# A change to a kernel

A Trainium2 kernel in Tile. Each change is traced through the code before it is run; then its result is given, and at the end why.

## The inputs

From the reference program:

~~~python
kernel_name = 'mk_gnn_ffn_d4_gnn_r32_202eb6'
~~~

The reference program's inputs, by name, type and shape:

~~~text
x: float32 [3125, 256]
src: int32 [50000]
dst: int32 [50000]
L0_gnn_W: float32 [256, 256]
L0_gnn_att_src: float32 [4, 64]
L0_gnn_att_dst: float32 [4, 64]
L0_gnn_bias: float32 [256]
L0_ffn_router_w: float32 [8, 256]
L0_ffn_w1: float32 [8, 256, 256]
L0_ffn_b1: float32 [8, 256]
L0_ffn_w2: float32 [8, 256, 256]
L0_ffn_b2: float32 [8, 256]
L1_gnn_W1: float32 [256, 256]
L1_gnn_a1_src: float32 [4, 64]
L1_gnn_a1_dst: float32 [4, 64]
L1_gnn_W2: float32 [256, 256]
L1_gnn_a2_src: float32 [1, 256]
L1_gnn_a2_dst: float32 [1, 256]
L1_ffn_U_i: float32 [256, 256]
L1_ffn_V_i: float32 [256, 256]
L1_ffn_b_i: float32 [256]
L1_ffn_U_f: float32 [256, 256]
L1_ffn_V_f: float32 [256, 256]
L1_ffn_b_f: float32 [256]
L1_ffn_U_c: float32 [256, 256]
L1_ffn_V_c: float32 [256, 256]
L1_ffn_b_c: float32 [256]
L1_ffn_U_o: float32 [256, 256]
L1_ffn_V_o: float32 [256, 256]
L1_ffn_b_o: float32 [256]
L2_gnn_W1: float32 [256, 256]
L2_gnn_b1: float32 [256]
L2_gnn_W2: float32 [256, 256]
L2_gnn_b2: float32 [256]
L2_gnn_W3: float32 [256, 256]
L2_gnn_b3: float32 [256]
L2_ffn_Wr: float32 [256, 8]
L2_ffn_br: float32 [8]
L2_ffn_ln_g: float32 [8, 256]
L2_ffn_ln_b: float32 [8, 256]
L2_ffn_W1: float32 [8, 256, 1024]
L2_ffn_b1: float32 [8, 1024]
L2_ffn_W2: float32 [8, 1024, 256]
L2_ffn_b2: float32 [8, 256]
L3_gnn_W: float32 [256, 256]
L3_ffn_Wg: float32 [256, 8]
L3_ffn_bg: float32 [8]
L3_ffn_W1: float32 [8, 256, 512]
L3_ffn_b1: float32 [8, 512]
L3_ffn_W2: float32 [8, 512, 256]
L3_ffn_b2: float32 [8, 256]
~~~

## The kernel

This version passes the check below. Parts that the changes do not touch are left out, as marked.

~~~python
from contextlib import ExitStack
import concourse.bass as bass
import concourse.tile as tile
from concourse import mybir
from concourse.ap import dram_disjoint_views
from concourse._compat import with_exitstack
from concourse.masks import make_identity
F32 = mybir.dt.float32
I32 = mybir.dt.int32
BF16 = mybir.dt.bfloat16
FP16 = mybir.dt.float16
AF = mybir.ActivationFunctionType
ALU = mybir.AluOpType
AX = mybir.AxisListType
PSUM = bass.MemoryType.PSUM
DRAM = bass.MemoryType.DRAM
P = 128
N = 3125
NT = 25
NP = NT * P
LAST = N - (NT - 1) * P
D = 256
KD = D // P
NH, HC = 4, 64
E = 8
EP, ET = 125, 400
DUMP = NP * NP
GRP = 5
# ... lines 29 to 35 stand in the diff
BEHIND = 22
RUNS = -(-(EP * ET // RUN + 1 + (MANY - 1) * (P // RUN)) // 16) * 16
EACH = NP + P
FOUR = 4
SLOTS = (2 * N + E * (P - 1)) // P
PE_ONLY, SP_ONLY = (mybir.EngineType.PE,), (mybir.EngineType.SP,)
GROUPS, CHUNK = 2, 49
ROUNDS = 5
SKIP = 20
TOL = 2.0**-16
EPS = 1e-5
NEG = -1.0e30
TINY = 1e-25
def spans(width):
    return [(t, min(width, NT - t)) for t in range(0, NT, width)]
def even_spans(width):
    count = -(-NT // width)
    cuts = [-(-NT * i // count) for i in range(count + 1)]
    return [(a, b - a) for a, b in zip(cuts, cuts[1:])]
class Net:
    def __init__(self, ctx, tc, w, out):
        self.tc, self.nc, self.w, self.out = tc, tc.nc, w, out
        nc = tc.nc
        const = ctx.enter_context(tc.tile_pool(name="const", bufs=1))
        dram = ctx.enter_context(tc.tile_pool(name="dram", bufs=1, space=DRAM))
        self.x = const.tile([P, NT, D], F32, name="x")
        self.ident = const.tile([P, P], F32, name="ident")
        make_identity(nc, self.ident)
        self.ones = const.tile([P, P], F32, name="ones")
        nc.vector.memset(self.ones, 1.0)
        self.expo = const.tile([P, NT], F32, name="expo")
        nc.vector.memset(self.expo, -0.5)
        self.flags = const.tile([1, 6], F32, name="flags")
        nc.vector.memset(self.flags, 0.0)
        self.deg = const.tile([P, NT], F32, name="deg")
        self.real = const.tile([P, NT], F32, name="real")
        nc.vector.memset(self.real, 1.0)
        nc.vector.tensor_reduce(self.real[:, NT - 1 :], self.ident[:, 0:LAST], AX.X, ALU.add)
        self.slots = dram.tile([E * EACH, D + 1], F32, name="slots")
        self.results = dram.tile([2 * NP + SLOTS * P, D], F32, name="results")
        self.after = const.tile([P, P], F32, name="after")
        nc.gpsimd.affine_select(
            out=self.after, in_=self.ones, compare_op=ALU.is_gt, fill=0.0, base=0,
            pattern=[[1, P]], channel_multiplier=-1,
        )
        self.from_ = const.tile([P, GROUPED, MANY], I32, name="from")
        self.within = const.tile([P, GROUPED, MANY], F32, name="within")
        self.places = const.tile([P, GROUP], F32, name="places")
        nc.gpsimd.iota(
            self.places, pattern=[[1, GROUP]], base=0, channel_multiplier=0,
            allow_small_or_imprecise_dtypes=True,
        )
        self.rows = [dram.tile([NP, D], F32, name=f"rows{i}") for i in range(4)]
        self.ct = dram.tile([DUMP + P, 1], F32, name="ct")
        self.slot_views = dram_disjoint_views(self.slots, 8)
        self.result_views = dram_disjoint_views(self.results, 4)
        self.ctm = self.ct[0:DUMP, :].rearrange("(t p d) o -> p t (d o)", p=P, d=NP)
    def pool(self, ctx, name, bufs, **kw):
        if "space" not in kw:
            kw["reuse_waits"] = "tile"
        return ctx.enter_context(self.tc.tile_pool(name=name, bufs=bufs, **kw))
    def load(self, pool, name, shape, rearrange=None, **kw):
        t = pool.tile(shape, F32, name=name)
        src = self.w[name]
        self.nc.sync.dma_start(t, src.rearrange(rearrange, **kw) if rearrange else src)
        return t
    def load_matrix(self, pool, name, cols):
        return self.load(pool, name, [P, KD, cols], "(k p) o -> p k o", p=P)
    def load_row(self, pool, name, cols):
        t = pool.tile([P, cols], F32, name=name)
        self.nc.sync.dma_start(t, self.w[name].to_broadcast([P, cols]))
        return t
    def load_x(self):
        nc, xin = self.nc, self.w["x"]
        nc.vector.memset(self.x[:, NT - 1, :], 0.0)
        full = (NT - 1) * P
        for t0 in range(0, NT - 1, 6):
            rows = xin[t0 * P : (t0 + 6) * P, :]
            nc.sync.dma_start(self.x[:, t0 : t0 + 6, :], rows.rearrange("(t p) d -> p t d", p=P))
        nc.sync.dma_start(self.x[:LAST, NT - 1, :], xin[full:N, :])
    def store_x(self, t0, n):
        nc = self.nc
        whole = min(n, NT - 1 - t0)
        if whole > 0:
            rows = self.out[t0 * P : (t0 + whole) * P, :]
            nc.sync.dma_start(
                rows.rearrange("(t p) d -> p t d", p=P), self.x[:, t0 : t0 + whole, :]
# ... lines 123 to 146 left out
    def normed(self, dst, src, stats, t):
        mean, rstd = stats(t)
        self.nc.vector.tensor_scalar(
            dst, src[:, t, :], mean, rstd, op0=ALU.subtract, op1=ALU.mult
# ... lines 151 to 168 left out
    def edges_by_window(self, ctx, c, keep):
# ... lines 170 to 173 left out
        picks = c.tile([EP, ET // PICK], I32, name="picks")
# ... lines 175 to 177 left out
        runs = dram.tile([RUNS, 2 * P], I32, name="runs")
# ... lines 179 to 181 left out
        def number(name, pattern, rows=P, to=None, channel=0):
            shape = [rows] + [size for step, size in pattern]
# ... lines 184 to 188 left out
            if to is None:
                return t
            short = to.tile(shape, FP16, name=name + "s")
            nc.vector.tensor_copy(short, t)
            return short
        starts = number("starts", [[WIN, 2 * HALF]])
        base = number("base", [[WIN * HALF, 2]], HALF, channel=WIN)
        base32 = number("basegroup", [[0, 1]], GROUPED, channel=GROUP)
        nc.vector.tensor_scalar(base32, base32, float(APART * P), None, op0=ALU.add)
        self.keys3 = number("keys3", [[1, NT * WIN], [0, TILES]], to=keep)
        self.keys6 = number("keys6", [[1, P], [0, 2 * TILES]], to=keep)
        self.rows32 = number("rows32", [[1, 2 * WIN], [0, 2 * TILES]], to=keep)
# ... lines 201 to 206 left out
        nc.vector.tensor_tensor(
            below, pickf.unsqueeze(1).to_broadcast(three),
            starts[:EP, :].unsqueeze(2).to_broadcast(three), op=ALU.is_lt,
        )
        some = c.tile([EP, 2 * HALF], F32, name="some")
        nc.vector.tensor_reduce(some, below, AX.X, ALU.add)
        row = c.tile([HALF, 3], I32, name="row")
        first = c.tile([HALF, 3], F32, name="first")
        nc.vector.memset(first, 0.0)
# ... lines 216 to 221 left out
        two = GROUP // WIN
# ... lines 223 to 226 left out
        for m, cut in ((HALF, slice(0, 2)), (GROUPED, slice(2, 3))):
            nc.vector.tensor_scalar(
                first[:m, cut], ps[:m, cut], float(PICK), float(-PICK),
                op0=ALU.mult, op1=ALU.add,
            )
        nc.vector.tensor_scalar(first, first, 0.0, None, op0=ALU.max)
        nc.vector.tensor_copy(row, first)
        nc.vector.tensor_scalar(row, row, RUN.bit_length() - 1, None, op0=ALU.logical_shift_right)
        rows = c.tile([HALF, 3, MANY], I32, name="rows")
        for j in range(MANY):
            nc.vector.tensor_scalar(
                rows[:, :, j], row, float(j * P // RUN), None, op0=ALU.add
            )
        return runs, rows, (base, base32), psum
    def edges_by_column(self, c, keep, after, runs, rows, bases, psum):
        nc = self.nc
        raw = c.tile([HALF, 2, CAP, 2], I32, name="raw")
        raw32 = c.tile([GROUPED, MANY * P, 2], I32, name="rawgroup")
        with self.tc.issue_after(self.last_pow):
# ... lines 246 to 252 left out
            for j in range(MANY):
# ... lines 254 to 263 left out
    def numbers_by_group(self, c, keep, raw, base, psum):
        nc = self.nc
        sides = [GROUPED, MANY * P]
# ... lines 267 to 274 left out
        nc.vector.scalar_tensor_tensor(
            inside, rel, float(GROUP), inside, op0=ALU.is_lt, op1=ALU.mult
        )
        self.found = keep.tile([GROUPED, 1], F32, name="found")
        nc.vector.tensor_reduce(self.found, inside, AX.X, ALU.add)
        nc.vector.scalar_tensor_tensor(rel, rel, 1.0, inside, op0=ALU.add, op1=ALU.mult)
        nc.vector.tensor_scalar(rel, rel, -1.0, None, op0=ALU.add)
        for of, to in ((source, self.from_), (rel, self.within)):
            pt = psum.tile([P, 512], F32, name="tabp")
            for j in range(MANY):
# ... lines 285 to 288 left out
            nc.vector.tensor_copy(
                to, pt[:, : MANY * GROUPED].rearrange("p (j w) -> p w j", w=GROUPED)
            )
    def numbers_by_column(self, c, keep, raw, base, psum):
        nc = self.nc
        sides = [HALF, 2, CAP]
        part = c.tile(sides, I32, name="part")
# ... lines 296 to 309 left out
        nc.vector.scalar_tensor_tensor(
            inside, rel, float(WIN), inside, op0=ALU.is_lt, op1=ALU.mult
        )
        key = c.tile(sides, F32, name="key")
        nc.vector.scalar_tensor_tensor(key, high, float(WIN), rel, op0=ALU.mult, op1=ALU.add)
        for t in (key, rel):
            nc.vector.scalar_tensor_tensor(t, t, 1.0, inside, op0=ALU.add, op1=ALU.mult)
            nc.vector.tensor_scalar(t, t, -1.0, None, op0=ALU.add)
        turned = []
        for name, of in (("relt", rel), ("lowt", low), ("keyt", key)):
            to = keep.tile([P, 2 * HALF, TILES], FP16, name=name)
            for i in range(2):
# ... lines 322 to 327 left out
                nc.scalar.copy(
                    to[:, i * HALF : (i + 1) * HALF, :],
                    pt[:, : TILES * HALF].rearrange("p (j w) -> p w j", w=HALF),
                )
            turned.append(to)
        self.relt, self.lowt, self.keyt = turned
    def count_degrees(self, ctx, c):
        nc = self.nc
        relt = self.relt
        one = self.pool(ctx, "tabdeg", 1, space=PSUM)
        odd = relt.rearrange("p (q two) j -> p q two j", two=2)[:, :, 1, :]
        out = c.tile([P, HALF, TILES], FP16, name="outside")
        nc.vector.tensor_scalar(out, odd, 0.0, float(WIN), op0=ALU.is_ge, op1=ALU.mult)
        nc.vector.tensor_add(odd, odd, out)
        pd = one.tile([P, 512], F32, name="pd")
# ... lines 343 to 358 left out
        def sums():
            nc.vector.tensor_scalar(self.deg, pd[:, :NT], 1.0, None, op0=ALU.add)
            matched = c.tile([P, 2], F32, name="matched")
            nc.vector.tensor_reduce(matched[:, 0:1], pd[:, :NT], AX.X, ALU.add)
            nc.vector.tensor_reduce(matched[:, 1:2], pd[:, APART:NT], AX.X, ALU.add)
            pm = one.tile([P, 512], F32, name="pm")
# ... lines 365 to 372 left out
            nc.vector.tensor_scalar(
                self.flags[:, 0:1], pm[:1, :1], -1.0, float(EP * ET), op0=ALU.mult, op1=ALU.add
# ... lines 375 to 380 left out
    def on_all_partitions(self, to, col, psum):
        nc = self.nc
        for t0, n in spans(4):
# ... lines 384 to 389 left out
            nc.scalar.copy(to[:, t0 * P : (t0 + n) * P], pr[:, : n * P])
    def table(self, keep):
        nc = self.nc
        with ExitStack() as ctx:
# ... lines 394 to 400 left out
            block = 3 * P // WIN
            for w0 in range(0, 2 * HALF, block):
                n = min(block, 2 * HALF - w0)
                cols = out.tile([P, NT, block * WIN], F32, name="cols")
# ... lines 405 to 445 left out
    def build_table(self):
        nc = self.nc
        with ExitStack() as ctx:
# ... lines 449 to 451 left out
            si = c.tile([EP, ET], I32, name="si")
            di = c.tile([EP, ET], I32, name="di")
            nc.sync.dma_start(si, self.w["src"].rearrange("(p t) -> p t", t=ET))
            nc.sync.dma_start(di, self.w["dst"].rearrange("(p t) -> p t", t=ET))
            before = c.tile([P, P], F32, name="before")
# ... lines 457 to 470 left out
            nc.vector.scalar_tensor_tensor(key, sf, float(NP), df, op0=ALU.mult, op1=ALU.add)
            self.degrees(ctx, c, wk, di)
            cnt = c.tile([EP, ET], F32, name="cnt")
            prior = c.tile([EP, ET], F32, name="prior")
            idx = c.tile([EP, ET], I32, name="idx")
            block = 40
            for t0 in range(0, ET, 4):
# ... lines 478 to 485 left out
                mine = key[:, four].unsqueeze(2).to_broadcast([EP, 4, EP])
                nc.vector.tensor_tensor(eq, kt, mine, op=ALU.is_equal)
                nc.vector.tensor_reduce(cnt[:, four], eq, AX.X, ALU.add)
                lower = before[:EP, :EP].unsqueeze(1).to_broadcast([EP, 4, EP])
                nc.vector.tensor_tensor(eq, eq, lower, op=ALU.mult)
                nc.vector.tensor_reduce(prior[:, four], eq, AX.X, ALU.add)
                if (t0 + 4) % block == 0:
                    b = slice(t0 + 4 - block, t0 + 4)
                    first = wk.tile([EP, block], F32, name="first")
                    nc.vector.tensor_scalar(first, prior[:, b], 0.0, None, op0=ALU.is_equal)
                    rel = wk.tile([EP, block], F32, name="rel")
                    nc.vector.tensor_scalar(rel, key[:, b], dump[:EP], None, op0=ALU.subtract)
                    nc.vector.tensor_mul(rel, rel, first)
# ... lines 499 to 507 left out
    def degrees(self, ctx, c, wk, di):
# ... lines 509 to 515 left out
        half = c.tile([EP, ET], I32, name="half")
# ... lines 517 to 526 left out
        for t0 in range(0, ET, eight):
            hot = []
            for part, size in zip(parts, (NT, P)):
                three = [EP, eight, size]
                to = wk.tile(three, BF16, name=f"hot{size}")
                nc.vector.tensor_tensor(
                    to, iota[:EP, :size].unsqueeze(1).to_broadcast(three),
                    part[:, t0 : t0 + eight].unsqueeze(2).to_broadcast(three), op=ALU.is_equal,
                )
                hot.append(to)
# ... lines 537 to 542 left out
    def table_columns(self, pool, t0, n, width, loops, few=GRP):
# ... lines 544 to 557 left out
    def put_rows(self, to, src, t0, n):
        self.nc.scalar.dma_start(
            to[t0 * P : (t0 + n) * P, :].rearrange("(t p) d -> p t d", p=P), src[:, t0 : t0 + n, :]
        )
    def attention_weights(self, pool, name, att, nh):
# ... lines 563 to 565 left out
        for i, a in enumerate(att):
# ... lines 567 to 572 left out
            nc.vector.tensor_reduce(
                wt[:, :, D + i * nh : D + (i + 1) * nh], prod, AX.X, ALU.add
# ... lines 575 to 581 left out
    def prepare(self, pool, psum, name, nh, hv):
# ... lines 583 to 586 left out
        nc.vector.tensor_reduce(most, sources.rearrange("p t h -> p h t"), AX.X, ALU.max)
# ... lines 588 to 590 left out
        nc.vector.tensor_reduce(top, pt[:nh, :P], AX.X, ALU.max)
        diag = pool.tile([nh, nh], F32, name=name + "diag")
        nc.vector.tensor_scalar(diag, self.ident[:nh, :nh], top, None, op0=ALU.mult)
# ... lines 594 to 608 left out
        for t0, n in spans(5):
# ... lines 610 to 615 left out
    def sweep(self, ctx, name, nh, psum, source, target, begin, step, finish):
# ... lines 617 to 634 left out
        for i, (t0, n) in enumerate(chunks):
# ... lines 636 to 638 left out
            for s in range(NT):
                v = []
                for h in range(nh):
                    if h % two == 0:
                        pair = vpool.tile([P, two, wide * P], F32, name="v")
                    to = pair[:, h % two, :w]
                    nc.vector.scalar_tensor_tensor(
                        to, q[:, h, :w], source[:, s, h : h + 1], cols[s],
                        op0=ALU.max, op1=ALU.mult,
                    )
                    v.append(to)
# ... lines 650 to 660 left out
    def missed(self, pool, psum, name, den, need, flag):
# ... lines 662 to 665 left out
        nc.vector.tensor_scalar(low, low, -1.0, 1.0, op0=ALU.mult, op1=ALU.add)
        nc.vector.tensor_mul(low, low, need.unsqueeze(2).to_broadcast([P, NT, nh]))
        count = pool.tile([P, 1], F32, name=name + "count")
        nc.vector.tensor_reduce(count, low, AX.XY, ALU.add)
# ... lines 670 to 672 left out
    def attend4(self, ctx, name, psum, hv, prepared, loops, need, flag, done, ready=None):
        nc = self.nc
        nh = NH
        one = self.pool(ctx, name + "one", 1)
# ... lines 677 to 679 left out
        dens = one.tile([P, NT, nh], F32, name=name + "dens")
        if loops:
            own = one.tile([P, NT, nh], F32, name=name + "own")
            nc.vector.tensor_max(own, source, target)
            owns = one.tile([P, NT, nh], F32, name=name + "owns")
# ... lines 685 to 687 left out
        def step(acc, s, v):
            first, last, w = s == 0, s == NT - 1, v[0].shape[-1]
            for h in range(nh):
                r = h % 2 * HC
                nc.tensor.matmul(
                    acc[h // 2][r : r + HC, :w], hv[:, s, h * HC : (h + 1) * HC], v[h],
                    start=first, stop=last, tile_position=(0, r),
                )
            for h in range(nh):
                r = h * 32
                nc.tensor.matmul(
                    acc[2][r : r + 32, :w], small[:, s, h : h + 1].to_broadcast([P, 32]), v[h],
                    start=first, stop=last, tile_position=(0, r),
                )
        def finish(t0, n, acc):
            raw = one.tile([P, 3, 512], F32, name="raw")
# ... lines 704 to 717 left out
            def rows(j):
# ... lines 719 to 725 left out
                if loops:
                    mine = two.tile([P, nh, HC], F32, name="mine")
                    for h in range(nh):
                        nc.scalar.mul(
                            mine[:, h, :], hv[:, t, h * HC : (h + 1) * HC], own[:, t, h : h + 1]
                        )
                    nc.vector.tensor_add(mine, mine, num)
                    num = mine
# ... lines 734 to 745 left out
    def attend1(self, ctx, name, psum, hv, need, flag, done):
        nc = self.nc
        one = self.pool(ctx, name + "one", 1)
        two = self.pool(ctx, name + "two", 2)
        accp = self.pool(ctx, name + "acc", 6, space=PSUM)
        small, source, target = self.prepare(one, psum, name, 1, hv)
        nc.vector.tensor_copy(hv[:, :, D : D + 1], small)
        dens = one.tile([P, NT, 1], F32, name=name + "dens")
# ... lines 754 to 832 left out
    def gnn1(self):
        nc, x = self.nc, self.x
        with ExitStack() as ctx:
# ... lines 836 to 842 left out
            with ExitStack() as first:
                c1 = self.pool(first, "g1const1", 1)
                wk = self.pool(first, "g1work", 2)
# ... lines 846 to 861 left out
                psum = self.pool(first, "g1aps", 2, space=PSUM)
# ... lines 863 to 874 left out
                self.attend4(first, "g1a", psum, hv1, prepared, False, need, 2, between)
            def done(t, num, inv):
                nc.vector.scalar_tensor_tensor(
                    x[:, t, :], num, inv, x[:, t, :], op0=ALU.mult, op1=ALU.add
# ... lines 879 to 882 left out
    def project(self, pool, psum, xt, t, wt, att, nh, hv, scores):
# ... lines 884 to 889 left out
        for a, to in ((att[0], a_src), (att[1], a_dst)):
            prod = pool.tile([P, NH, HC], F32, name="prod")
            nc.vector.tensor_mul(prod, vals, a.rearrange("p (h c) -> p h c", c=HC))
            if nh == NH:
                nc.vector.tensor_reduce(to[:, t, :], prod, AX.X, ALU.add)
            else:
                nc.vector.tensor_reduce(to[:, t, :], prod, AX.XY, ALU.add)
        nc.vector.tensor_scalar(a_src02[:, t, :], a_src[:, t, :], -0.2, None, op0=ALU.mult)
    def attend(self, ctx, name, nh, loops, hv, scores, done):
# ... lines 899 to 903 left out
        one = self.pool(ctx, name + "one", 1)
# ... lines 905 to 907 left out
        for t0, n in spans(wide):
            w = n * P
            cols = self.table_columns(cpool, t0, n, cw, loops)
            best = one.tile([P, nh, cw], F32, name="best")
            for s in range(NT):
                off = two.tile([P, cw], F32, name="off")
                nc.vector.tensor_scalar(
                    off[:, :w], cols[s], 0.0, NEG, op0=ALU.is_equal, op1=ALU.mult
# ... lines 916 to 924 left out
            top = one.tile([P, wide, nh], F32, name="top")
            for j in range(n):
# ... lines 927 to 929 left out
                nc.vector.tensor_reduce(top[:, j, :], pt, AX.X, ALU.max)
# ... lines 931 to 933 left out
            nc.vector.scalar_tensor_tensor(tv, tv, 0.2, tv, op0=ALU.mult, op1=ALU.max)
            u = one.tile([P, 2, wide, nh], F32, name="u")
            nc.vector.tensor_sub(u[:, 0, :n, :], ad, tv)
            nc.vector.scalar_tensor_tensor(
                u[:, 1, :n, :], ad, 0.2, tv, op0=ALU.mult, op1=ALU.subtract
            )
            ub = one.tile([P, 2, nh, cw], F32, name="ub")
# ... lines 941 to 951 left out
            for s in range(NT):
# ... lines 953 to 964 left out
                nc.vector.scalar_tensor_tensor(vw, rw, -1.0, vw, op0=ALU.mult, op1=ALU.max)
# ... lines 966 to 972 left out
            raw = one.tile([HC + 1, NH, cw], F32, name="raw")
# ... lines 974 to 1026 left out
    def gnn1_general(self):
        nc, x = self.nc, self.x
        with ExitStack() as ctx:
# ... lines 1030 to 1034 left out
            with ExitStack() as first:
                c1 = self.pool(first, "gen_g1const1", 1)
# ... lines 1037 to 1050 left out
                psum2 = self.pool(first, "gen_g1ps2", 1, space=PSUM)
# ... lines 1052 to 1057 left out
                self.attend(first, "gen_g1a", NH, False, hv1, scores1, between)
# ... lines 1059 to 1067 left out
        for t0 in range(0, dense, wide):
# ... lines 1069 to 1094 left out
        for t0 in range(0, dense, wide):
# ... lines 1096 to 1116 left out
    def gcn(self, name, weights, biases, loops, experts, gather=True):
        nc, x = self.nc, self.x
        with ExitStack() as ctx:
# ... lines 1120 to 1208 left out
            def add(t, acc):
                nc.vector.scalar_tensor_tensor(
                    x[:, t, :], acc, disc[:, t : t + 1], x[:, t, :], op0=ALU.mult, op1=ALU.add
# ... lines 1212 to 1224 left out
    def recurrence(self, name, general=False):
        nc, x = self.nc, self.x
        Q, R, NG = 4, 32, 3
        J = D // Q
# ... lines 1229 to 1231 left out
        with ExitStack() as ctx:
# ... lines 1233 to 1239 left out
            nc.vector.tensor_scalar(bs[:, : 2 * J], bs[:, : 2 * J], 0.5, None, op0=ALU.mult)
            for t, first, rest in ((us, 0.5, 1.0), (vs, 0.25, 0.5)):
                for cut, factor in ((slice(0, 2 * J), first), (slice(2 * J, W), rest)):
                    if factor != 1.0:
                        for k in range(KD):
                            nc.vector.tensor_scalar(
                                t[:, k, :, cut], t[:, k, :, cut], factor, None, op0=ALU.mult
# ... lines 1247 to 1278 left out
            with ExitStack() as inner:
# ... lines 1280 to 1291 left out
                def round_(begin=0):
                    first = wk.tile([P, 2, J], F32, name="first")
# ... lines 1294 to 1297 left out
                    for i in range(2):
                        nc.vector.transpose(
                            first[:, i, :], start_t[:, i].rearrange("p k r -> p (k r)")
                        )
                    h = [first[:, 0, :], ends[:, 0, 0, :]]
                    cell = [first[:, 1, :], ends[:, 1, 0, :]]
                    ht = [start_t[:, 0], hist[:, 0, L - 1]]
                    hc = [None] * G
                    def carried(g):
                        to = wk.tile([P, J], F32, name=f"hc{g}")
                        nc.vector.tensor_mul(to, h[g], cell[g])
                        return to
# ... lines 1310 to 1313 left out
                    for s in range(begin, L):
                        for g in range(G):
# ... lines 1316 to 1329 left out
                            nc.vector.scalar_tensor_tensor(
                                ig, z[:, 0:J], 1.0, z[:, 2 * J :], op0=ALU.add, op1=ALU.mult
                            )
                            now = wk.tile([P, J], F32, name=f"cell{g}")
                            made = nc.vector.scalar_tensor_tensor(
                                now, hc[g], 0.5, ig, op0=ALU.mult, op1=ALU.add
# ... lines 1336 to 1343 left out
                            nc.vector.scalar_tensor_tensor(
                                h[g], z[:, J : 2 * J], 1.0, tcell, op0=ALU.add, op1=ALU.mult
# ... lines 1346 to 1357 left out
                nc.vector.tensor_reduce(last, self.ident[:, R - 1 :: R], AX.X, ALU.add)
                nc.vector.tensor_scalar(last, last, -1.0, 1.0, op0=ALU.mult, op1=ALU.add)
                nc.vector.tensor_mul(moved, moved, moved)
                nc.vector.tensor_scalar(moved, moved, 4 * TOL * TOL, None, op0=ALU.is_le)
                nc.vector.tensor_scalar(moved, moved, -1.0, 1.0, op0=ALU.mult, op1=ALU.add)
                nc.vector.tensor_scalar(
                    moved[:, :, 1, :], moved[:, :, 1, :], last, None, op0=ALU.mult
                )
                count = wk.tile([P, 1], F32, name="count")
                nc.vector.tensor_reduce(count, moved, AX.XYZ, ALU.add)
# ... lines 1368 to 1370 left out
            with ExitStack() as inner:
                hall = self.pool(inner, name + "all", 1).tile([P, KD, NP], F32, name="hall")
                nc.gpsimd.memset(hall[:, :, T:], 0.0)
                for k in range(KD):
                    nc.vector.tensor_scalar(
                        hall[:, k, :T].rearrange("p (b g s) -> p g s b", g=G, s=L),
                        hist[:, :, :, k, :], 0.5, None, op0=ALU.mult,
# ... lines 1378 to 1389 left out
class Gathered:
    def __init__(self, net, places, rows, hs, loops, start, each, whole, done):
        self.net, self.rows, self.hs, self.loops, self.done = net, rows, hs, loops, done
        self.pool, self.hots, self.psum = places
        self.start, self.each, self.whole = start, each, whole
        self.todo = [
            (t, g, j) for t in range(start, NT) for j in range(MANY) for g in range(QUAD)
# ... lines 1397 to 1414 left out
    def upto(self, share):
        while self.next < NT and (self.next + 1 - self.start) * self.each <= share * self.whole - 5:
            self.tile(self.next)
            self.next += 1
    def tile(self, t):
        net, nc = self.net, self.net.nc
        four = [P, QUAD * MANY, GROUP]
        hot = self.hots.tile(four, F32, name="hot")
        w = (t - APART) * QUAD
        within = net.within[:, w : w + QUAD, :].rearrange("p g j -> p (g j)")
        nc.vector.tensor_tensor(
            hot, within.unsqueeze(2).to_broadcast(four),
            net.places.unsqueeze(1).to_broadcast(four), op=ALU.is_equal,
        )
        acc = self.psum.tile([P, 512], F32, name="edgeacc")
        if self.loops:
            nc.tensor.matmul(
                acc[:, :D], net.ident, self.hs[:, t, :], start=True, stop=False,
                skip_group_check=True,
            )
        base = (t - self.start) * QUAD * MANY
        for j in range(MANY):
            for g in range(QUAD):
                n = base + j * QUAD + g
                nc.tensor.matmul(
                    acc[g * GROUP : (g + 1) * GROUP, :D], hot[:, g * MANY + j, :], self.got[n],
                    start=(j == 0 and not self.loops), stop=(j == MANY - 1),
                    tile_position=(0, g * GROUP), skip_group_check=True,
                )
                self.fetch(n + 1 + BEHIND)
        self.done(t, acc[:, :D])
class Experts:
    def __init__(self, net, ctx, name, hid, router, w1, b1, w2, b2, bias=None, gain=None,
                 shift=None, keep_tokens=False, weighted=True, store=False,
                 few=2):
        self.net, self.nc, self.tc, self.name, self.hid = net, net.nc, net.tc, name, hid
        self.names = (w1, w2)
        self.own, self.keep, self.weighted, self.store = gain is not None, keep_tokens, weighted, store
        nc = self.nc
        self.ctx, self.few, self.mats = ctx, few, [None, None]
        c = self.c = net.pool(ctx, name + "const", 1)
        self.router = net.load_matrix(c, router, E)
        self.bias = net.load_row(c, bias, E) if bias else None
        self.b2 = net.load(c, b2, [E, D])
        self.params = net.w[name[:2] + "_params"]
        three = [P, NT, E]
        self.logits = c.tile(three, F32, name="logits")
        self.sel = c.tile(three, F32, name="sel")
        self.pos = c.tile(three, F32, name="pos")
        self.slotf = c.tile([P, NT, 2], F32, name="slotf")
        self.sloti = c.tile([P, NT, 2], I32, name="sloti")
        self.first = c.tile([P, E], F32, name="first")
        self.upto = c.tile([P, E], F32, name="upto")
        nc.gpsimd.iota(
            self.first, pattern=[[EACH, E]], base=0, channel_multiplier=0,
            allow_small_or_imprecise_dtypes=True,
        )
        self.place = c.tile([P, 1], F32, name="place")
        nc.gpsimd.iota(
            self.place, pattern=[[0, 1]], base=0, channel_multiplier=1,
            allow_small_or_imprecise_dtypes=True,
        )
        self.rows_to = c.tile([P, NT, 2], F32, name="rowsto")
        nc.gpsimd.iota(
            self.rows_to, pattern=[[2 * P, NT], [1, 2]], base=0, channel_multiplier=2,
            allow_small_or_imprecise_dtypes=True,
        )
        self.share = c.tile([P, NT, 2], F32, name="share")
        self.valid = c.tile([P, SLOTS], I32, name="valid")
        self.result_rows = c.tile([P, SLOTS], F32, name="resultrows")
        self.regs = c.tile([1, SLOTS, 4], I32, name="regs")
        if few != 2:
            self.zeros = c.tile([P, FOUR * (D + 1)], F32, name="zeros")
            nc.vector.memset(self.zeros, 0.0)
        self.whose = c.tile([P, 3, E], F32, name="whose")
        self.behind = c.tile([P, 3], F32, name="behind")
        for i, (each, base) in enumerate(((FOUR, 0), (P // FOUR, 0), (P // FOUR, P))):
            number = c.tile([P, E], F32, name=f"number{i}")
            nc.gpsimd.iota(
                number, pattern=[[-each, E]], base=base, channel_multiplier=1,
                allow_small_or_imprecise_dtypes=True,
            )
            mine = self.whose[:, i, :]
            nc.vector.tensor_scalar(mine, number, 0.0, None, op0=ALU.is_ge)
            nc.vector.scalar_tensor_tensor(
                mine, number, float(each), mine, op0=ALU.is_lt, op1=ALU.mult
            )
            nc.vector.tensor_mul(number, number, mine)
            nc.vector.tensor_reduce(self.behind[:, i : i + 1], number, AX.X, ALU.add)
        self.earlier = c.tile([P, E, E], F32, name="earlier")
        nc.vector.memset(self.earlier, 0.0)
        for e in range(1, E):
            nc.vector.memset(self.earlier[:, e, 0:e], 1.0)
    def begin(self, ctx):
        self.wk = self.net.pool(ctx, self.name + "front", 2)
        self.big = self.net.pool(ctx, self.name + "frontrows", 4 // self.few)
        self.nc.vector.tensor_copy(self.upto, self.first)
        self.sent = 0
    def open_weights(self, which):
        nc, size = self.nc, 2 * self.hid
        with self.tc.using_default_side("right"):
            pool = self.net.pool(self.ctx, self.name + f"w{which}", 1)
            t = self.mats[which] = pool.tile([P, E * size], F32, name="w")
        for e in range(E):
            nc.sync.dma_start(
                t[:, e * size : (e + 1) * size].rearrange("p (k o) -> p k o", k=size // self.cols(which)),
                self.net.w[self.names[which]][e].rearrange("(k p) o -> p k o", p=P),
            )
    def cols(self, which):
        return D if which else self.hid
    def normalized(self, src, dsts):
        nc, n = self.nc, len(src)
        mv = self.wk.tile([P, self.few, 2], F32, name="mv")
        for j, x in enumerate(src):
            st = self.wk.tile([P, 6], F32, name="bnst")
            nc.vector.bn_stats(st, x)
            nc.vector.bn_aggr(mv[:, j, :], st)
        rstd = self.wk.tile([P, self.few], F32, name="rstd")
        nc.vector.tensor_scalar(rstd[:, :n], mv[:, :n, 1], EPS, None, op0=ALU.add)
        nc.gpsimd.tensor_tensor(rstd[:, :n], rstd[:, :n], self.net.expo[:, :n], op=ALU.pow)
        for j, x in enumerate(src):
            nc.vector.tensor_scalar(
                dsts[j], x, mv[:, j, 0:1], rstd[:, j : j + 1], op0=ALU.subtract, op1=ALU.mult
            )
    def front(self, psum, t0, n):
        nc, net, wk, x = self.nc, self.net, self.wk, self.net.x
        few = self.few
        ts = slice(t0, t0 + n)
        src = [x[:, t, :] for t in range(t0, t0 + n)]
        got = {}
        def norm():
            rows = got["rows"] = self.big.tile([P, few, 2, D + 1], F32, name="rows")
            to = [rows[:, j, 0, :D] for j in range(n)]
            if self.own:
                plain = got["plain"] = self.big.tile([P, few, D], F32, name="plain")
                self.normalized(src, [plain[:, j, :] for j in range(n)])
                self.normalized([plain[:, j, :] for j in range(n)], to)
                got["tokens"] = [plain[:, j, :] for j in range(n)]
            else:
                self.normalized(src, to)
                got["tokens"] = to
            got["xnt"] = self.big.tile([P, few, KD, P], F32, name="xnt")
        def turn(j):
            net.transposed(psum, got["xnt"][:, j], got["tokens"][j])
            nc.scalar.copy(got["rows"][:, j, 1, :D], got["rows"][:, j, 0, :D])
            if self.keep:
                nc.vector.tensor_add(src[j], src[j], got["tokens"][j])
        def route():
            pl = psum.tile([P, 512], F32, name="tp")
            for j in range(n):
                net.product(pl[:, j * E : (j + 1) * E], got["xnt"][:, j], self.router)
            logits, sel = self.logits[:, ts, :], self.sel[:, ts, :]
            three, four = [P, n, E], [P, n, E, E]
            scores = pl[:, : n * E].rearrange("p (t e) -> p t e", e=E)
            if self.bias is not None:
                nc.vector.tensor_add(logits, scores, self.bias.unsqueeze(1).to_broadcast(three))
            else:
                nc.vector.tensor_copy(logits, scores)
            other = logits.unsqueeze(2).to_broadcast(four)
            mine = logits.unsqueeze(3).to_broadcast(four)
            tied = self.big.tile([P, few, E, E], F32, name="tied")[:, :n]
            ahead = self.big.tile([P, few, E, E], F32, name="ahead")[:, :n]
            nc.vector.tensor_tensor(tied, other, mine, op=ALU.is_equal)
            nc.vector.tensor_mul(tied, tied, self.earlier.unsqueeze(1).to_broadcast(four))
            nc.vector.tensor_tensor(ahead, other, mine, op=ALU.is_gt)
            nc.vector.tensor_add(ahead, ahead, tied)
            nc.vector.tensor_reduce(sel, ahead, AX.X, ALU.add)
            nc.vector.tensor_scalar(sel, sel, 2.0, None, op0=ALU.is_lt)
            if t0 + n == NT:
                nc.vector.tensor_mul(sel, sel, net.real[:, ts].unsqueeze(2).to_broadcast(three))
        def place():
            pr = psum.tile([P, 512], F32, name="tp")
            sel, pos = self.sel[:, ts, :], self.pos[:, ts, :]
            flat = sel.rearrange("p t e -> p (t e)")
            w = n * E
            nc.tensor.matmul(pr[:, :w], net.after, flat, start=True, stop=True)
            nc.tensor.matmul(pr[:, w : 2 * w], net.ones, flat, start=True, stop=True)
            for j in range(n):
                nc.vector.tensor_add(pos[:, j, :], pr[:, j * E : (j + 1) * E], self.upto)
                nc.vector.tensor_add(
                    self.upto, self.upto, pr[:, w + j * E : w + (j + 1) * E]
                )
            far = float(2**17)
            slots = self.slotf[:, ts, :]
            q = wk.tile([P, few, E], F32, name="q")[:, :n]
            nc.vector.scalar_tensor_tensor(q, pos, -far, sel, op0=ALU.add, op1=ALU.mult)
            nc.vector.tensor_reduce(slots[:, :, 0], q, AX.X, ALU.min)
            nc.vector.tensor_scalar(slots[:, :, 0], slots[:, :, 0], far, None, op0=ALU.add)
            q = wk.tile([P, few, E], F32, name="q")[:, :n]
            nc.vector.tensor_mul(q, pos, sel)
            nc.vector.tensor_reduce(slots[:, :, 1], q, AX.X, ALU.max)
            nc.vector.tensor_copy(self.sloti[:, ts, :], slots)
            nc.vector.tensor_copy(got["rows"][:, :n, :, D], self.rows_to[:, ts, :])
        def clear():
            three = [P, 3, E]
            ends = wk.tile(three, F32, name="ends")
            nc.vector.tensor_mul(
                ends, self.whose, self.upto.unsqueeze(1).to_broadcast(three)
            )
            end = wk.tile([P, 3], F32, name="end")
            nc.vector.tensor_reduce(end, ends, AX.X, ALU.add)
            block = wk.tile([P, 2], I32, name="block")
            nc.vector.tensor_scalar(block, end[:, 1:], float(FOUR - 1), None, op0=ALU.add)
            nc.vector.tensor_scalar(
                block, block, FOUR.bit_length() - 1, None, op0=ALU.logical_shift_right
            )
# ... lines 1621 to 1627 stand in the diff
                nc.vector.memset(zeros, 0.0)
            else:
# ... lines 1630 to 1636 stand in the diff
        def send(j):
            t = t0 + j
            m = P if t < NT - 1 else LAST
            for r in range(2):
                nc.gpsimd.indirect_dma_start(
                    out=net.slot_views[(2 * t + r) % len(net.slot_views)],
                    out_offset=bass.IndirectOffsetOnAxis(ap=self.sloti[:m, t, r : r + 1], axis=0),
                    in_=got["rows"][:m, j, r, :], in_offset=None,
                )
        pieces = [norm] + [lambda j=j: turn(j) for j in range(n)] + [route, place]
        self.sent += n
        if self.sent == NT:
            pieces.append(clear)
        return pieces + [lambda j=j: send(j) for j in range(n)]
    def schedule(self, pool):
        nc = self.nc
        count = pool.tile([P, E], F32, name="count")
        nc.vector.tensor_sub(count, self.upto, self.first)
        whole = pool.tile([P, E], I32, name="whole")
        nc.vector.tensor_scalar(whole, count, float(P - 1), None, op0=ALU.add)
        nc.vector.tensor_scalar(whole, whole, 7, None, op0=ALU.logical_shift_right)
        tiles = pool.tile([P, E], F32, name="tiles")
        nc.vector.tensor_copy(tiles, whole)
        last = pool.tile([P, E], F32, name="last")
        nc.vector.tensor_tensor_scan(
            last, tiles, tiles, 0.0, op0=ALU.add, op1=ALU.bypass
        )
        three = [P, SLOTS, E]
        number = pool.tile([P, SLOTS], F32, name="number")
        nc.gpsimd.iota(
            number, pattern=[[1, SLOTS]], base=0, channel_multiplier=0,
            allow_small_or_imprecise_dtypes=True,
        )
        experts = pool.tile([P, E], F32, name="experts")
        nc.gpsimd.iota(
            experts, pattern=[[1, E]], base=0, channel_multiplier=0,
            allow_small_or_imprecise_dtypes=True,
        )
        past = pool.tile(three, F32, name="past")
        nc.vector.tensor_tensor(
            past, number.unsqueeze(2).to_broadcast(three),
            last.unsqueeze(1).to_broadcast(three), op=ALU.is_ge,
        )
        expert = pool.tile([P, SLOTS], F32, name="expert")
        nc.vector.tensor_reduce(expert, past, AX.X, ALU.add)
        nc.vector.tensor_mul(past, past, tiles.unsqueeze(1).to_broadcast(three))
        start = pool.tile([P, SLOTS], F32, name="start")
        nc.vector.tensor_reduce(start, past, AX.X, ALU.add)
        nc.vector.tensor_tensor(
            past, expert.unsqueeze(2).to_broadcast(three),
            experts.unsqueeze(1).to_broadcast(three), op=ALU.is_equal,
        )
        nc.vector.tensor_mul(past, past, count.unsqueeze(1).to_broadcast(three))
        left = pool.tile([P, SLOTS], F32, name="left")
        nc.vector.tensor_reduce(left, past, AX.X, ALU.add)
        nc.vector.tensor_sub(start, number, start)
        nc.vector.scalar_tensor_tensor(
            left, start, float(-P), left, op0=ALU.mult, op1=ALU.add
        )
        nc.vector.tensor_scalar(self.valid, left, self.place, None, op0=ALU.is_gt)
        nc.gpsimd.iota(
            self.result_rows, pattern=[[P, SLOTS]], base=2 * NP, channel_multiplier=1,
            allow_small_or_imprecise_dtypes=True,
        )
        regs = self.regs
        nc.vector.scalar_tensor_tensor(
            start, expert, float(E), start, op0=ALU.is_lt, op1=ALU.mult
        )
        nc.vector.tensor_scalar(expert, expert, float(E - 1), None, op0=ALU.min)
        nc.vector.tensor_copy(regs[:, :, 0], expert[0:1, :])
        nc.vector.tensor_scalar(
            regs[:, :, 1], expert[0:1, :], float(2 * self.hid), None, op0=ALU.mult
        )
        nc.vector.tensor_scalar(start, start, float(P), None, op0=ALU.mult)
        nc.vector.scalar_tensor_tensor(
            start, expert, float(EACH), start, op0=ALU.mult, op1=ALU.add
        )
        nc.vector.tensor_scalar(
            regs[:, :, 2], start[0:1, :], float(E * EACH - P), None, op0=ALU.min
        )
    def weights(self, pool):
# ... lines 1718 to 1720 left out
        if self.weighted:
            col = pool.tile([P, NT], F32, name="col")
            nc.vector.tensor_reduce(col, self.logits, AX.X, ALU.max)
# ... lines 1724 to 1727 left out
            nc.vector.tensor_reduce(col, comb, AX.X, ALU.add)
# ... lines 1729 to 1732 left out
        for r in range(2):
            mine = pool.tile(three, F32, name="mine")
            nc.vector.tensor_tensor(
                mine, self.pos, self.slotf[:, :, r : r + 1].to_broadcast(three), op=ALU.is_equal
            )
            nc.vector.tensor_mul(mine, mine, comb)
            nc.vector.tensor_reduce(share[:, :, r], mine, AX.X, ALU.add)
# ... lines 1740 to 1742 left out
    def run(self, planned=False):
        nc, net, tc, x = self.nc, self.net, self.tc, self.net.x
# ... lines 1745 to 1748 left out
        with ExitStack() as ctx:
# ... lines 1750 to 1763 left out
            def load(i):
# ... lines 1765 to 1768 left out
                at = nc.values_load(
                    self.regs[0:1, i, 2:3], SP_ONLY, min_val=0, max_val=E * EACH - P,
# ... lines 1771 to 1779 left out
            def turn(i):
# ... lines 1781 to 1796 left out
                to = st["to"] = wk.tile([P, 1], I32, name="to")
                mine = self.result_rows[:, i : i + 1]
                nc.vector.copy_predicated(mine, self.valid[:, i : i + 1], st["rows"][:, D : D + 1])
                nc.vector.tensor_copy(to, mine)
# ... lines 1801 to 1831 left out
            def shrink(i):
                st = state.pop(i)
                py = psy.tile([P, 512], F32, name="py")
# ... lines 1835 to 1841 left out
                nc.gpsimd.indirect_dma_start(
                    out=net.result_views[i % len(net.result_views)],
                    out_offset=bass.IndirectOffsetOnAxis(ap=st["to"], axis=0),
# ... lines 1845 to 1862 left out
            for t0, n in spans(3):
# ... lines 1864 to 1879 left out
                for j in range(n):
                    t = t0 + j
                    m = P if t < NT - 1 else LAST
                    for r in range(2):
                        nc.vector.scalar_tensor_tensor(
                            x[:m, t, :], got[:m, j, r, :], share[:m, t, r : r + 1], x[:m, t, :],
                            op0=ALU.mult, op1=ALU.add,
# ... lines 1887 to 1931 left out
def gnn_ffn_kernel(ctx: ExitStack, tc: tile.TileContext, w, out: bass.AP):
    net = Net(ctx, tc, w, out)
# ... lines 1934 to 1937 left out
        f0.run(planned=True)
# ... lines 1939 to 1941 left out
    with ExitStack() as part:
        c = net.pool(part, "last", 1)
        total = c.tile([1, 1], F32, name="total")
        nc.vector.tensor_reduce(total, net.flags, AX.X, ALU.add)
        bad = c.tile([1, 1], I32, name="bad")
# ... lines 1947 to 1950 left out
def laid_out(inputs):
# ... lines 1952 to 1975 left out
    for part, to in (("U", "lstm_u"), ("V", "lstm_v"), ("b", "lstm_b")):
        gate = [a[f"L1_ffn_{part}_{g}"].reshape(-1, *quarters) for g in gates]
        a[to] = np.stack(gate, axis=2)
# ... lines 1979 to 2000 left out
~~~

## The check

Each version is built for the chip and then run in the instruction-level simulator with its race detector on. The run must end, and the outputs must be finite and agree with the reference within bounds. A version can fail by a data race, a semaphore race, a deadlock, NaN or inf, wrong values, a read of memory that it has not written, or a refusal by the build. The simulator fills memory that was never written with NaN and refuses most reads of bytes that still belong to an earlier tile. Tile gives a tile its slot at its first write; tiles of one tag take their slots in the order in which the code first writes them, while other ready work may be reordered; a deadlock over slots is found when the kernel is built.

## Change 1, to the kernel above

~~~diff
--- before.py
+++ after.py
@@ -29,7 +29,7 @@
 WIN, HALF = 16, 100
 CAP, RUN, PICK = 384, 32, 25
 TILES = CAP // P
-GROUP, MANY = 32, 5
+GROUP, MANY = 32, 4
 QUAD = P // GROUP
 APART = 16
 GROUPED = (NT - APART) * QUAD
@@ -1621,7 +1621,7 @@
             nc.vector.tensor_copy(end[:, 1:], block)
             to = wk.tile([P, 3], I32, name="zeroto")
             nc.vector.tensor_add(to, end, self.behind)
-            view = net.slot_views[0]
+            views = [net.slot_views[(2 * t0 + 2 + i) % len(net.slot_views)] for i in range(3)]
             if few == 2:
                 zeros = self.big.tile([P, few, 2, D + 1], F32, name="rows")
                 zeros = zeros.rearrange("p t r d -> p (t r d)")
@@ -1630,7 +1630,7 @@
                 zeros = self.zeros
             for i, (m, size) in enumerate(((FOUR * E, 1), (P, FOUR), (P, FOUR))):
                 nc.gpsimd.indirect_dma_start(
-                    out=view.rearrange("(b r) d -> b (r d)", r=size),
+                    out=views[i].rearrange("(b r) d -> b (r d)", r=size),
                     out_offset=bass.IndirectOffsetOnAxis(ap=to[:m, i : i + 1], axis=0),
                     in_=zeros[:m, : size * (D + 1)], in_offset=None,
                 )
~~~

### Trace

1. Hunks.
   - `GROUP, MANY = 32, 4`: alters `RUNS`, the `rows` tile, `raw32` [36, MANY*P, 2], `from_`/`within` [P, 36, MANY], the `pt` columns, `hot` and the fetch count per tile in `Gathered`.
   - `views = [...]`: the three zero scatters of `clear` get three views of `net.slots` instead of `slot_views[0]`.
   - `out=views[i].rearrange(...)`: scatter i uses view i; offsets `to[:m, i]` and the zeros are unchanged.

2. Shapes for MANY = 4. `GROUPED` = 9*4 = 36. `RUNS`: 50000//32 = 1562; 1562+1+3*4 = 1575, rounded up to 1584. With 5 it was 1579, also 1584, so the `runs` tile keeps its size. `raw32` covers 512 edges per group instead of 640. `pt[:, : MANY * GROUPED]` is 144 of 512 columns, inside one bank. `rows` has four entries; the column windows use CAP = 384 = 3*128, so three are enough. `hot` is [P, 16, 32], matching `hot[:, g * MANY + j, :]` with a maximum of 3*4+3 = 15. Shapes agree.

3. Does `Gathered` still index correctly? `base = (t - self.start) * QUAD * MANY` steps by 16; n runs base..base+15, and `todo` is ordered t, j, g, matching `j * QUAD + g`. The stop flag falls at j = 3. `self.fetch(n + 1 + BEHIND)` looks 22 ahead. The body of `fetch` and its buffer ring are left out, so its bound cannot be confirmed.

4. Is 512 enough? 50000 edges over 3125 nodes give 16 per node on average, so 512 per group of 32, before the start rounding down by PICK = 25 and RUN = 32. Many groups would overflow; 640 had room. What catches this? `self.found` sums `inside`, and `matched[:, 1:2]` sums `pd[:, APART:NT]`, the true edge count of the same columns. `self.flags` is reduced into `total`, then `bad`, and `gnn1_general` and `build_table` exist as another path. The printed lines suggest a shortage raises a flag and the general path recomputes. The comparison and the branch are in omitted lines, so wrong values remain possible but are not shown.

5. Which bytes do the three scatters touch? `self.upto` holds each expert's end row, based on e*EACH = 3328e, a multiple of 4. For i = 0, `whose` uses each = 4 and m = 32, with size 1: rows end..end+3 of all eight experts. For i = 1 and 2, `block = (end + 3) >> 2`, size 4, 32 blocks each: rows from ceil4(end) through 128 rows; i = 1 has experts 0-3 (base 0), i = 2 experts 4-7 (base P).

6. Are these disjoint? Take end = 781: i = 0 writes 781..784; block = 196, so i = 1 writes 784..911. Row 784 is written twice. End = 780: i = 0 writes 780..783 and the blocks start at 780, sharing four rows. End = 782: 782..785 against 784.., sharing two. The overlap is therefore never empty: i = 0 meets i = 1 for experts 0-3 and i = 2 for experts 4-7. Scatters 1 and 2 do not meet each other.

7. What orders them? Before, all used `slot_views[0]`, so the write-after-write dependency on one view made each wait. Now, for the last front with few = 2, t0 = 24: (50, 51, 52) % 8 = views 2, 3, 4. `dram_disjoint_views(self.slots, 8)` declares the views disjoint, so no dependency between them is made. All three issue from gpsimd, but the Trainium skill's DMA page says DMAs through the same engine or queue are not ordered in their writes; only a completion semaphore orders them. The shared `zeros` source is only read, which adds no edge.

8. Do the sends collide? For t = 24 they use views 48 % 8 = 0 and 1, with real token rows below end; zero rows start at end. Bytes are disjoint there. Older sends on views 2 to 4 are only waited on. The equal zero values hide the overlap from the numbers but not from a race detector.

9. Weighing. The overlap of scatter 0 with scatters 1 and 2 holds for every end value, and the views removed the only visible ordering. The MANY shortage appears to lead to the general path and comes later as a value matter. A pass would need the detector to accept the views' declared disjointness. Forecast: a data race between the zero scatters on `slots`.

Verdict before the run: it fails with a data race (chance of passing: 27 in 100).

### Result

The version failed with a data race.

~~~text
RaceCondition: Single-core race (core 0)
WRITE(slots_76) without proper synchronization with prior op WRITE(slots_76) that updates DMASW0_49 to 128, but this WRITE only waited on DMASW0_49 >= 112. Both are SDMA packets (numbered per (queue, engine) ring, over the whole run, in the order their producers registered them): prior is packet #56 on SWDGE queue 0 (qPoolDynamic) engine 1; current is packet #57 on SWDGE queue 0 (qPoolDynamic) engine 0: different SDMA engines of one queue, and nothing but a waited semaphore orders packets across engines. Remedy: wait the earlier DMA's semaphore before issuing the later one, or keep every packe [cut]
Prior Instruction I-6736 :  PL DMACopy wait:S[DVE_49]>=1435 out=[dt.float32@slots_76_set:[[257, 26624], [1, 257]]] in=[dt.float32@zeros_112_set:[[1028, 32], [1, 257]], dt.int32@zeroto_6732_set:[[3, 32], [1, 1]], R[Pool_last_index_6734]] queue=qPoolDynamic mode=Copy oob_is_err=True cce_op=AluOpType.bypass single_packet=False ant_dge_precooked=False  update:S[DMASW0_49]+=16
Current Instruction I-6739 :  PL DMACopy wait:S[DMASW1_49]>=112 out=[dt.float32@slots_76_set:[[1028, 6656], [1, 1028]]] in=[dt.float32@zeros_112_set:[[1028, 128], [1, 1028]], dt.int32@zeroto_6732_set+1:[[3, 128], [1, 1]], R[Pool_last_index_6737]] queue=qPoolDynamic mode=Copy oob_is_err=True cce_op=AluOpType.bypass single_packet=False ant_dge_precooked=False  update:S[DMASW1_49]+=16
~~~

## Trying a fix

Steps 5 to 7 found it: prior I-6736 is scatter i = 0 (32 rows of 257), current I-6739 is a block scatter (128 of 1028), waiting only DMASW1_49 >= 112, not DMASW0_49 for 128. The message is cut in its remedy. Scatter 0 overlaps both others, so all three need one view.

~~~diff
--- before.py
+++ after.py
@@ -1622,5 +1622,5 @@
             to = wk.tile([P, 3], I32, name="zeroto")
             nc.vector.tensor_add(to, end, self.behind)
-            views = [net.slot_views[(2 * t0 + 2 + i) % len(net.slot_views)] for i in range(3)]
+            views = [net.slot_views[(2 * t0 + 2) % len(net.slot_views)]] * 3
             if few == 2:
                 zeros = self.big.tile([P, few, 2, D + 1], F32, name="rows")
~~~

One view gives scatters 1 and 2 a wait on scatter 0's full count, while the clears stay off the fixed slot_views[0], with t0 = 24 on view 2. Sends on other views write rows below end, disjoint from the zeros. The main risk is MANY = 4: 512 edges per group probably fall short, and the comparison with found and the general path sit in left-out lines, so wrong values could show next. That flag path likely holds. Chance of passing: 73 in 100.

The patched version passed the check.

The run confirms that ordering both block scatters behind scatter 0 removes the race; it was not run on a chip. The patch cures but over-orders: it is enough that scatters 1 and 2 are each ordered after scatter 0. They never meet each other, but in one view they can no longer run at the same time. "waiting only" is false: the message credits a wait on `DMASW0_49` >= 112. "t0 = 24 on view 2" guesses at left-out lines, and the index is 0 where t0 is 3 modulo 4.

## Why change 1 failed

The deciding rule is in the message, and the Trainium skill's page "DMA: Bandwidth & Descriptors" agrees: nothing but a waited semaphore orders packets across SDMA engines. Before the change the same overlapping rows went through the one `slot_views[0]`, whose dependency made each scatter wait.

On a chip both writes carry zeros to the shared rows, so either order leaves the same bytes; only the checker objects.

The trace in hindsight. Steps 5 to 7 decided it, and they hold in what the verdict needs.

Step 6 recounts correctly: 781..784 against 784 onward shares one row, 782 shares two, 780 four. Step 1 says that the new `MANY` alters `RUNS`, which is false: step 2 shows that it stays 1584. The verdict does not rest on it.

Step 7 rested partly on a guess: t0 = 24 assumes few = 2 and the last front's extent, which is not printed. The race message reads from a tile named `zeros`, and such a tile is made only where `few != 2`, so the front that raced was not the one the step took. Any t0 gives three different views modulo 8, so the finding stands.

Steps 3 and 4 rested on left-out lines. The patched version keeps MANY = 4 and passed, so neither the fetch count nor a shortage made it fail on these inputs. The run does not show whether 512 edges per group sufficed or the general path recomputed the result.

To carry over. When DMA writes are moved from one view of a DRAM tensor to views declared disjoint, work out the byte ranges of each pair of writes; where two share a row, the later must be ordered behind the earlier, as by a waited semaphore, and the check asks for that even if both write the same value from one queue.
